# A change to a kernel

A Trainium2 kernel in Tile for eight cores. Each change is traced through the code before it is run; then its result is given, and at the end why.

## The inputs

From the reference program:

~~~python
kernel_name = 'mk_early_fusion_d1_tok_img256_r4_e97e09'
~~~

The reference program's inputs, by name, type and shape, before any split over the cores:

~~~text
x: bfloat16 [32, 1, 224, 224]
txt: bfloat16 [32, 32, 64]
L0_tok_W: bfloat16 [64, 64]
L0_tok_b: bfloat16 [64]
L0_attn_Wq: bfloat16 [64, 64]
L0_attn_bq: bfloat16 [64]
L0_attn_Wk: bfloat16 [64, 64]
L0_attn_bk: bfloat16 [64]
L0_attn_Wv: bfloat16 [64, 64]
L0_attn_bv: bfloat16 [64]
L0_ffn_router_w1: bfloat16 [64, 32]
L0_ffn_router_b1: bfloat16 [32]
L0_ffn_router_w2: bfloat16 [32, 6]
L0_ffn_router_b2: bfloat16 [6]
L0_ffn_expert_w1: bfloat16 [6, 64, 64]
L0_ffn_expert_b1: bfloat16 [6, 64]
L0_ffn_expert_w2: bfloat16 [6, 64, 64]
L0_ffn_expert_b2: bfloat16 [6, 64]
L0_ffn_expert_w3: bfloat16 [6, 64, 64]
L0_ffn_expert_b3: bfloat16 [6, 64]
~~~

## The kernel

This version passes the check below. Parts that the changes do not touch are left out, as marked.

~~~python
import random
import numpy as np
import ml_dtypes
from concourse import bass, mybir
from concourse.libnrt import PhysicalAddress, get_dma_mask_from_physical, logical_to_physical_core_id
F32 = mybir.dt.float32
BF = mybir.dt.bfloat16
ACTF = mybir.ActivationFunctionType
ALU = mybir.AluOpType
AX = mybir.AxisListType
I32 = mybir.dt.int32
ENG = mybir.EngineType
D = 64
NT = 7
TP = 117
TOK = NT * TP
TW = 832
EPS = 1e-5
BLK = ((0, 4), (4, 7))
GR = ((0, 0, 2), (0, 2, 4), (0, 4, 7), (1, 4, 7), (1, 0, 2), (1, 2, 4))
NG = len(GR)
LATE = 4
N_RANKS = 8
T_A = (50.0 / 64.0) ** 8
T_C = (20.0 / 8.0) ** 2
def input_shard_spec():
    ax = ("core_a", "core_b", "hbm")
    return {"x": (ax, None, None, None), "txt": (ax, None, None)}
class Plan:
    LAT = {"PE": 0.2, "ACT": 0.16, "DVE": 0.16, "POOL": 0.25, "DMA": 0.2}
    def __init__(self, banks=8, start=None):
        self.ops = []
        self.banks = []
        self.nb = banks
        self.start = start or {}
    def op(self, eng, fn, deps=(), alloc=None, frees=None, lag=0.0, due=None, at=0.0):
        o = dict(
            eng=eng, fn=fn, deps=[d for d in deps if d is not None], alloc=alloc, frees=frees, lag=lag, due=due,
            i=len(self.ops), succ=[], at=at, rank=0.0,
        )
        for d in o["deps"]:
            d["succ"].append(o)
        if frees is not None:
            frees["left"] += 1
        self.ops.append(o)
        return o
    def bank(self):
        self.banks.append(dict(left=0, at=None, tile=None))
        return self.banks[-1]
    def urgency(self, noise, rng):
        for o in reversed(self.ops):
            c = min(o["eng"].values())
            lf = o["due"] if o["due"] is not None else 1e3
            for u in o["succ"]:
                lf = min(lf, u["ls"] - o["lag"] - 0.16)
            o["ls"] = lf - c
            o["pr"] = o["ls"] + (rng.uniform(-noise, noise) if noise else 0.0)
    def simulate(self):
        free = {e: self.start.get(e, 0.0) for e in ("PE", "ACT", "DVE", "POOL", "DMA")}
        bank_free = [0.0] * self.nb
        todo = [len(o["deps"]) for o in self.ops]
        left = {id(b): [b["left"], 0.0] for b in self.banks}
        place, end, on, order = {}, {}, {}, []
        cand = [o for o in self.ops if not o["deps"]]
        while cand:
            best = None
            bf = min(bank_free)
            for o in cand:
                if o["alloc"] is not None and bf > 1e8:
                    continue
                for e, c in o["eng"].items():
                    t = max(free[e], o["at"])
                    for d in o["deps"]:
                        j = d["i"]
                        lat = 0.0 if on[j] == e and e in ("PE", "DMA") else 0.12 if on[j] == e else self.LAT[on[j]]
                        r = end[j] + d["lag"] + lat
                        if r > t:
                            t = r
                    if o["alloc"] is not None and bf > t:
                        t = bf
                    key = (t, o["pr"], t + c)
                    if best is None or key < best[0]:
                        best = (key, o, e, t, c)
            if best is None:
                return None
            _, o, e, t, c = best
            cand.remove(o)
            i = o["i"]
            end[i], on[i] = t + c, e
            free[e] = t + c
            order.append((t, len(order), o, e))
            if o["alloc"] is not None:
                k = min((b for b in range(self.nb) if bank_free[b] <= t), key=lambda b: bank_free[b])
                place[id(o["alloc"])] = k
                bank_free[k] = 1e9
            if o["frees"] is not None:
                f = left[id(o["frees"])]
                f[0] -= 1
                f[1] = max(f[1], t + c + self.LAT[e])
                if f[0] == 0:
                    bank_free[place[id(o["frees"])]] = f[1]
            for u in o["succ"]:
                todo[u["i"]] -= 1
                if todo[u["i"]] == 0:
                    cand.append(u)
        assert len(order) == len(self.ops)
        return max(end.values()), order, place
    def solve(self, gaps, tries, noise=1.5, seed=0):
        rng = random.Random(seed)
        best = None
        for k in range(tries):
            gap = gaps[k % len(gaps)]
            for o in self.ops:
                if o["due"] is not None:
                    o["due"] = o["rank"] * gap
            self.urgency(noise if k >= len(gaps) else 0.0, rng)
            r = self.simulate()
            if r is not None and (best is None or r[0] < best[0]):
                best = r
        return best
    def emit(self, result, bank_tile, filler=None, since=0.0):
        _, order, place = result
        busy = since
        for t, _, o, e in sorted(order, key=lambda x: (x[0], x[1])):
            if filler is not None and e == "PE":
                for _ in range(int((t - busy - 0.1) / filler[1])):
                    filler[0]()
                busy = max(busy, t + o["eng"]["PE"])
            if o["alloc"] is not None:
                o["alloc"]["tile"] = bank_tile(place[id(o["alloc"])], "ps")
            o["fn"](e)
    def inline(self, take):
        for o in self.ops:
            if o["alloc"] is not None:
                o["alloc"]["tile"] = take()
            o["fn"](next(iter(o["eng"])))
def _consts():
    eye = np.eye(128, dtype=np.float32)
    c = np.zeros((128, 256), np.float32)
    c[:64, 0:64] = c[:64, 64:128] = np.eye(64) - 1.0 / 64
    c[:64, 128:192] = c[:64, 192:256] = np.eye(64)
    one = np.zeros((128, 2), np.float32)
    one[:64, 0] = one[64:, 1] = 1.0 / 64
    tie = np.zeros((128, 12), np.float32)
    tie[96, :] = np.tile((5 - np.arange(6)) * 2e-6, 2)
    bm = np.zeros((128, 128), np.float32)
    bm[:64, :64] = bm[64:, 64:] = 1.0 / 64
    return np.concatenate([eye, c, one, tie, np.ones((128, 128)), bm], axis=1).astype(ml_dtypes.bfloat16)
def _spread():
    m = np.zeros((128, 2, 3, 2, 64), np.float32)
    for h in range(2):
        for e in range(6):
            m[64 * h + e, h, e // 2, e % 2, :] = 1.0
    return m.reshape(128, 768).astype(ml_dtypes.bfloat16)
def _peers(arm):
    rank = arm.logical % N_RANKS
    base = arm.logical - rank
    phys = [logical_to_physical_core_id(base + r, arm.node_id_4) for r in range(N_RANKS)]
    dst = PhysicalAddress.from_phys(phys[0], node_id=arm.node_id_4)
    masks = [get_dma_mask_from_physical(p, phys[0]) for p in phys]
    return rank, dst, masks
def kernel(tc, ins, outs):
# ... lines 163 to 167 left out
    mm = nc.tensor.matmul
# ... lines 169 to 173 left out
    ):
        turn = [0]
        at = {}
        def gps(name, tag="b"):
            if tag == "any":
                tag = "sbab"[turn[0] % 4]
                turn[0] += 1
            ids = {"s": (0, 1, 2), "b": (3, 4), "a": (5,), "c": (6,), "o": (7,)}[tag]
            at[tag] = at.get(tag, -1) + 1
            return bank_tile(ids[at[tag] % len(ids)], name)
        def bank_tile(i, name):
            return psum.tile([128, 512], F32, name=name, tag=f"k{i}")
        nc.scalar.preload_act_table_set("natural_log_exp_and_others")
        x_sb = dp.tile([112, 8 * 224], BF, name="x_sb")
        nc.sync.dma_start(
            out=x_sb[:],
            in_=names["x"][:, :, :, :].rearrange("b c (h p) w -> (b c h) (p w)", p=8),
        )
        cst = wp.tile([128, 654], BF, name="cst")
        ctab = nc.inline_tensor(_consts(), name="ctab")
        nc.scalar.dma_start(out=cst[:], in_=ctab[:, :])
        ident = cst[:, 0:128]
        Cm = cst[0:64, 128:192]
        CmD = cst[0:64, 128:256]
        I64 = cst[0:64, 0:64]
        I64D = cst[0:64, 256:384]
        bmean = cst[:, 526:654]
        w_qkv = wp.tile([64, 5, 64], BF, name="w_qkv")
        for j in (3, 4):
            nc.scalar.dma_start(out=w_qkv[:, j, :], in_=names["tok_W"][:, :])
        WD = w_qkv[:, 3:5, :].rearrange("d a k -> d (a k)")
        bcol = wp.tile([64, 3], BF, name="bcol")
        for j, n in enumerate(("tok_b", "attn_bv", "attn_bq")):
            nc.gpsimd.dma_start(out=bcol[:, j : j + 1], in_=names[n][:].unsqueeze(1))
        for j, n in enumerate(("attn_Wq", "attn_Wk", "attn_Wv")):
            nc.sync.dma_start(out=w_qkv[:, j, :], in_=names[n][:, :])
            if j == 1:
                txt_sb = dp.tile([128, 64], BF, name="txt_sb")
                nc.sync.dma_start(out=txt_sb[:], in_=names["txt"][:, :, :].rearrange("b n d -> (b n) d"))
        Wq, Wk, Wv = (w_qkv[:, j, :] for j in range(3))
        bds = wp.tile([128, 5, 128], BF, name="bds")
        dve.memset(bds[:], 0.0)
        wcbd, wbd, cbd, abd, wr1 = (bds[:, j, :] for j in range(5))
        xpT = dp.tile([128, 2, TW], BF, name="xpT")
        dve.memset(xpT[:], 0.0)
        epst = wp.tile([128, 1], F32, name="epst")
        dve.memset(epst[:], EPS)
        xh = [dp.tile([128, TW], BF, name=f"xh{q}") for q in range(2)]
        sqs = [dp.tile([128, TW], BF, name=f"sq{q}") for q in range(2)]
        xc = [dp.tile([128, TW], BF, name=f"xc{q}") for q in range(2)]
        V = [dp.tile([128, NT, 2, 65], BF, name=f"V{q}") for q in range(2)]
        G = [dp.tile([128, 2, TOK], BF, name=f"G{q}") for q in range(2)]
        xadd = dp.tile([128, 1], F32, name="xadd")
        nc.gpsimd.memset(xadd[:], 0.0)
        xk = [dp.tile([128, TW], BF, name=f"xk{q}") for q in range(2)]
        adj = [dp.tile([128, TOK], BF, name=f"adj{q}") for q in range(2)]
        wv2 = wp.tile([128, 128], BF, name="wv2")
        nc.gpsimd.memset(wv2[:], 0.0)
        for q in range(2):
            nc.gpsimd.memset(xh[q][:, TOK:TW], 0.0)
            nc.gpsimd.memset(xc[q][:, TOK:TW], 0.0)
            nc.gpsimd.memset(sqs[q][:, TOK:TW], 0.0)
            nc.gpsimd.memset(adj[q][:], 0.0)
            nc.gpsimd.memset(V[q][:, :, :, 64:65], 1.0)
            nc.gpsimd.memset(G[q][:], 0.0)
            if q == 0:
                w1raw = wp.tile([64, 416], BF, name="w1raw")
                nc.gpsimd.dma_start(
                    out=w1raw[:, 0:384].rearrange("d (e h) -> d e h", e=6),
                    in_=names["ffn_expert_w1"][:, :, :].rearrange("e d h -> d e h"),
                )
                nc.gpsimd.dma_start(out=w1raw[:, 384:416], in_=names["ffn_router_w1"][:, :])
        w1p = wp.tile([128, 2, 384], BF, name="w1p")
        nc.gpsimd.memset(w1p[:], 0.0)
        w2bd = wp.tile([128, 3, 128], BF, name="w2bd")
        nc.gpsimd.memset(w2bd[:], 0.0)
        wr2 = wp.tile([128, 12], BF, name="wr2")
        nc.gpsimd.memset(wr2[:], 0.0)
        b3bd = wp.tile([128, 2, 2, 64], BF, name="b3bd")
        nc.gpsimd.memset(b3bd[:], 0.0)
        b3r = wp.tile([128, 64], BF, name="b3r")
        nc.gpsimd.memset(b3r[:], 0.0)
        b2bd = wp.tile([128, 3, 130], BF, name="b2bd")
# ... lines 257 to 260 left out
        w3 = wp.tile([128, 3, 64], BF, name="w3")
# ... lines 262 to 264 left out
        b12 = wp.tile([128, 6], BF, name="b12")
# ... lines 266 to 270 left out
        br1 = wp.tile([64, 1], BF, name="br1")
# ... lines 272 to 277 left out
        def per_granule(shape, name, first=0):
            return {
                g: dp.tile([*shape, (hi - lo) * TP + 12], BF, name=f"{name}{g}")
                for g, (_, lo, hi) in enumerate(GR)
                if g >= first
            }
        P = [dp.tile([128, NT, 2, 3 * TP + 12], BF, name=f"P{j}") for j in range(2)]
# ... lines 285 to 289 left out
        wt = [dp.tile([128, 3, 2, 64], BF, name=f"wt{g}") for g in range(NG)]
# ... lines 291 to 303 left out
        spread = wp.tile([128, 2, 3, 128], BF, name="spread")
# ... lines 305 to 308 left out
        for g, (q, lo, hi) in enumerate(GR):
            mine.append(dp.tile([128, 2, (hi - lo) * 64], BF, name=f"mine{g}"))
            every.append(dp.tile([128, N_RANKS, 2 * (hi - lo) * 64], BF, name=f"every{g}"))
            nc.gpsimd.memset(mine[-1][96:128], 0.0)
        def cA(n, bias=False):
            return (0.145 if bias else 0.05) + 0.00083 * n
        def cD(n):
            return 0.125 + 0.00104 * n
        def cT(n):
            return 0.07 + 0.00104 * n
        def cS(n):
            return 0.07 + 0.00052 * n
        def cP(n):
            return 0.000513 * n
        def groups(g):
            return [(0, 2)] if GR[g][2] - GR[g][1] == 2 else [(0, 1), (1, 2)]
        def pair_view(ps, a, b, n):
            return ps[:, 0 : (b - a) * n].rearrange("k (h n) -> k h n", h=b - a)
        def pe(fn, cost, deps, bank, **kw):
            b, new = bank
            return cur[0].op({"PE": cost}, lambda e: fn(b["tile"]), deps, alloc=b if new else None, **kw)
        def ev(eng, fn, deps, bank=None, **kw):
            return cur[0].op(eng, lambda e: fn(e, bank["tile"] if bank else None), deps, frees=bank, **kw)
        def vec(fn, deps, cost, bank=None):
            return ev({"DVE": cost}, lambda e, ps: fn(ps), deps, bank)
        def take():
            return cur[0].bank()
        def add_bias(e, out, in_, b, relu=False):
            if e == "ACT":
                act(out, in_, ACTF.Relu if relu else ACTF.Identity, bias=b)
            elif relu:
                dve.tensor_scalar(out, in_, b, 0.0, op0=ALU.add, op1=ALU.max)
            else:
                dve.tensor_scalar(out, in_, b, None, op0=ALU.add)
        def copy(e, out, in_):
            if e == "ACT":
                act(out, in_, ACTF.Copy)
            else:
                dve.tensor_copy(out=out, in_=in_)
        cur = [None]
        bias = wp.tile([128, 4], F32, name="bias")
        bf = wp.tile([128, 10], F32, name="bf")
        flag = wp.tile([1, 1], I32, name="flag")
        tt, tr, ts = dve.tensor_tensor, dve.tensor_reduce, dve.tensor_scalar
        def plan_weights():
            b = take()
            def f(ps):
                mm(ps[:, 0:64], lhsT=WD, rhs=Cm, start=True, stop=True)
                mm(ps[:, 64:128], lhsT=WD, rhs=I64, start=True, stop=True)
                mm(ps[:, 128:192], lhsT=CmD, rhs=I64, start=True, stop=True)
            o = pe(f, 0.16, [], (b, True), at=3.4)
            wd = []
            for s in range(2):
                r = slice(64 * s, 64 * s + 64)
                wd.append(ev(
                    {"ACT": 0.21, "DVE": 0.265},
                    lambda e, ps, r=r: copy(e, bds[r, 0:3, r], ps[r, 0:192].rearrange("p (a b) -> p a b", a=3)), [o], b,
                ))
            b2 = take()
            def fb(ps):
                mm(ps[:, 0:1], lhsT=CmD, rhs=bcol[:, 0:1], start=True, stop=True)
                mm(ps[:, 1:2], lhsT=I64D, rhs=bcol[:, 0:1], start=True, stop=True)
                mm(ps[:, 2:3], lhsT=I64D, rhs=bcol[:, 0:1], start=True, stop=False)
                mm(ps[:, 2:3], lhsT=I64D, rhs=bcol[:, 1:2], start=False, stop=True)
            o = pe(fb, 0.1, [], (b2, True), at=4.2)
            wb = vec(lambda ps: dve.tensor_copy(out=bias[:, 0:3], in_=ps[:, 0:3]), [o], 0.07, b2)
            return wd, wb
        def plan_attn_weights():
            qkT = wp.tile([64, 3, 2, 64], BF, name="qkT")
            qD, kD, vD = (qkT[:, a].rearrange("p a b -> p (a b)") for a in range(3))
            b = take()
            def f(ps):
                mm(ps[0:64, 0:64], lhsT=Wq, rhs=I64, start=True, stop=True)
                mm(ps[0:64, 64:128], lhsT=Wk, rhs=Cm, start=True, stop=True)
                mm(ps[0:64, 128:192], lhsT=Wv, rhs=I64, start=True, stop=True)
            o = pe(f, 0.16, [], (b, True), at=5.6)
            def fc(e, ps, a0, a1):
                copy(
                    e, qkT[:, a0:a1],
                    ps[0:64, 64 * a0 : 64 * a1].rearrange("p (a b) -> p a b", b=64).unsqueeze(2).to_broadcast([64, a1 - a0, 2, 64]),
                )
            qk = ev({"ACT": 0.27, "DVE": 0.335}, lambda e, ps: fc(e, ps, 0, 2), [o], b)
            vv = ev({"ACT": 0.17, "DVE": 0.2}, lambda e, ps: fc(e, ps, 2, 3), [o], b)
            b = take()
            def f2(ps):
                mm(ps[:, 0:64], lhsT=qD, rhs=qkT[:, 1, 0, :], start=True, stop=True)
                mm(ps[:, 64:65], lhsT=kD, rhs=bcol[:, 2:3], start=True, stop=True)
            o = pe(f2, 0.08, [qk], (b, True))
            am = wp.tile([64, 3, 64], BF, name="am")
            bsq = wp.tile([64, 64], F32, name="bsq")
            rr = wp.tile([64, 2], F32, name="rr")
            rb = wp.tile([64, 2], BF, name="rb")
            ok = wp.tile([1, 2], F32, name="ok")
            a0 = vec(lambda ps: ts(am[:, 0, :], ps[0:64, 0:64], 0.125, None, op0=ALU.mult), [o], 0.131, b)
            oc = vec(lambda ps: ts(bias[:, 3:4], ps[:, 64:65], 0.125, None, op0=ALU.mult), [o], 0.07, b)
            wa = [oc]
            for s in range(2):
                r = slice(64 * s, 64 * s + 64)
                wa.append(ev(
                    {"DVE": 0.131, "ACT": 0.16},
                    lambda e, ps, r=r: act(abd[r, r], ps[r, 0:64], ACTF.Copy, scale=0.125) if e == "ACT"
                    else ts(abd[r, r], ps[r, 0:64], 0.125, None, op0=ALU.mult), [o], b,
                ))
            b = take()
            o = pe(lambda ps: mm(ps[:, 0:64], lhsT=vD, rhs=I64, start=True, stop=True), 0.06, [vv], (b, True))
            wv = []
            for s in range(2):
                r = slice(64 * s, 64 * s + 64)
                wv.append(ev({"DVE": 0.131, "ACT": 0.1}, lambda e, ps, r=r: copy(e, wv2[r, r], ps[r, 0:64]), [o], b))
            o = a0
            for k in range(2):
                b = take()
                o = pe(lambda ps, k=k: mm(ps[0:64, 0:64], lhsT=am[:, k, :], rhs=am[:, k, :], start=True, stop=True), 0.06, [o], (b, True))
                o = vec(lambda ps, k=k: dve.tensor_copy(out=am[:, k + 1, :], in_=ps[0:64, 0:64]), [o], 0.131, b)
            o = vec(lambda ps: tt(out=bsq[:], in0=am[:, 2, :], in1=am[:, 2, :], op=ALU.mult), [o], 0.135)
            o = vec(lambda ps: tr(out=rr[:, 0:1], in_=bsq[:], axis=AX.X, op=ALU.add), [o], 0.135)
            o2 = vec(lambda ps: tt(out=rr[:, 1:2], in0=bias[0:64, 3:4], in1=bias[0:64, 3:4], op=ALU.mult), [oc], 0.07)
            o = vec(lambda ps: dve.tensor_copy(out=rb[:], in_=rr[:]), [o, o2], 0.07)
            b = take()
            o = pe(lambda ps: mm(ps[:, 0:2], lhsT=cst[0:64, 398:526], rhs=rb[:], start=True, stop=True), 0.02, [o], (b, True))
            k0 = vec(lambda ps: ts(ok[:, 0:1], ps[0:1, 0:1], T_A, None, op0=ALU.is_le), [o], 0.065, b)
            k1 = vec(lambda ps: ts(ok[:, 1:2], ps[0:1, 1:2], T_C, None, op0=ALU.is_le), [o], 0.065, b)
            vec(lambda ps: tt(out=flag[:], in0=ok[:, 0:1], in1=ok[:, 1:2], op=ALU.mult), [k0, k1], 0.07)
            return wa, wv
        def plan_patches(wb):
            idv = ident[0:112, 0:112].rearrange("k (q h c) -> k q h c", q=2, h=2)
            xv = x_sb[:].rearrange("k (p w c) -> k w p c", p=8, c=8)
            xw = dp.tile([112, 28, 64], BF, name="xw")
            xwv = xw[:].rearrange("k w (p c) -> k w p c", c=8)
            res = []
            for q4 in range(4):
                sl = slice(7 * q4, 7 * q4 + 7)
                o = ev({"DVE": 0.302, "ACT": 0.467}, lambda e, ps, sl=sl: copy(e, xwv[:, sl], xv[:, sl]), [], at=3.25)
                b = take()
                def f(ps, q4=q4):
                    for i in range(NT):
                        for h in range(2):
                            mm(
                                ps[64 * h : 64 * h + 64, 56 * i : 56 * i + 56], lhsT=xw[:, 7 * q4 + i, :],
                                rhs=idv[:, :, h, :], start=True, stop=True,
                            )
                o = pe(f, 0.4, [o], (b, True))
                def g(e, ps, q4=q4):
                    ov = xpT[:, :, 0:TOK].rearrange("k q (i p) -> k i q p", p=TP)[:, :, :, 0:112]
                    ov = ov.rearrange("k i q (p r) -> k i q p r", r=4)[:, :, :, :, q4]
                    copy(e, ov, ps[:, 0:392].rearrange("k (i q p) -> k i q p", i=7, q=2))
                res.append(ev({"ACT": 0.378, "DVE": 0.473}, g, [o], b))
            b = take()
            idt = ident.rearrange("k (q h c) -> k q h c", q=2, h=2)
            def ft(ps):
                for h in range(2):
                    mm(ps[64 * h : 64 * h + 64, 0:64], lhsT=txt_sb[:], rhs=idt[:, :, h, :], start=True, stop=True)
            o = pe(ft, 0.1, [], (b, True), at=5.6)
            for q in range(2):
                def gt(ps, q=q):
                    pv = ps[:, 0:64].rearrange("k (q n) -> k q n", q=2)
                    ov = xpT[:, :, 0:TOK].rearrange("k q (i p) -> k q p i", p=TP)
                    ts(
                        ov[:, q, 112:116, :], pv[:, q, 0:28].rearrange("k (p i) -> k p i", i=7),
                        bias[:, 1:2], None, op0=ALU.subtract,
                    )
                res.append(vec(gt, [o, wb], 0.154, b))
            def gl(ps):
                pv = ps[:, 0:64].rearrange("k (q n) -> k q n", q=2)
                ov = xpT[:, :, 0:TOK].rearrange("k q (i p) -> k q p i", p=TP)
                ts(ov[:, :, 116, 0:4], pv[:, :, 28:32], bias[:, 1:2], None, op0=ALU.subtract)
            res.append(vec(gl, [o, wb], 0.133, b))
            return res
        def embed(ps, q, lo, hi, wpatch, wtxt, more):
            src = xpT[:, q, lo * TP : hi * TP].rearrange("k (i p) -> k i p", p=TP)
            dst = ps[:, 0 : (hi - lo) * TP].rearrange("k (i p) -> k i p", p=TP)
            mm(dst[:, :, 0:112], lhsT=wpatch, rhs=src[:, :, 0:112], start=True, stop=False, skip_group_check=True)
            mm(dst[:, :, 112:TP], lhsT=wtxt, rhs=src[:, :, 112:TP], start=False, stop=not more, skip_group_check=True)
        def normalize(out, x, xdep, sq, sdep, n, tag):
            r = {}
            b = take()
            o = pe(lambda ps: mm(ps[:, 0:n], lhsT=bmean, rhs=sq, start=True, stop=True), cP(n), sdep, (b, True))
            def ln(e, ps):
                r["ln"] = sp.tile([128, n], F32, name="lnv", tag=f"lnv{tag}", bufs=1)
                act(r["ln"][:], ps[:, 0:n], ACTF.Ln, bias=epst[:])
            def ex(e, ps):
                r["rs"] = sp.tile([128, n], BF, name="rs", tag=f"rs{tag}", bufs=1)
                act(r["rs"][:], r["ln"][:], ACTF.Exp, scale=-0.5)
            o = ev({"ACT": cA(n, True)}, ln, [o], b)
            o = ev({"ACT": cA(n)}, ex, [o])
            return vec(lambda ps: tt(out=out, in0=x, in1=r["rs"][:], op=ALU.mult), [o, *xdep], cS(n))
        def plan_prep(q, deps, blocks, direct):
            res = []
            for j, (lo, hi) in enumerate(blocks):
                sl = slice(lo * TP, hi * TP)
                n = (hi - lo) * TP
                b = take()
                o = pe(lambda ps, lo=lo, hi=hi: embed(ps, q, lo, hi, wcbd, cbd, False), cP(n), deps, (b, True))
                x = ev(
                    {"DVE": cD(n)} if direct else {"DVE": cD(n), "ACT": cA(n, True)},
                    lambda e, ps, sl=sl, n=n: add_bias(e, xc[q][:, sl], ps[:, 0:n], bias[:, 0:1]), [o], b,
                )
                if direct:
                    s2 = ev(
                        {"ACT": cA(n, True)},
                        lambda e, ps, sl=sl, n=n: act(sqs[q][:, sl], ps[:, 0:n], ACTF.Square, bias=bias[:, 0:1]), [o], b,
                    )
                else:
                    s2 = vec(lambda ps, sl=sl: tt(out=sqs[q][:, sl], in0=xc[q][:, sl], in1=xc[q][:, sl], op=ALU.mult), [x], cS(n))
                res.append(normalize(xh[q][:, sl], xc[q][:, sl], [x], sqs[q][:, sl], [s2], n, f"p{j}"))
            return res
        def plan_keys(q, xs, blocks):
            res = []
            for (lo, hi), x in zip(blocks, xs):
                end = slice(lo * TP, hi * TP if hi < NT else TW)
                n = (hi - lo) * TP
                def f(e, ps, end=end):
                    (nc.gpsimd if e == "POOL" else dve).tensor_scalar(xk[q][:, end], xh[q][:, end], xadd[:, 0:1], None, op0=ALU.add)
                res.append(ev({"DVE": 0.1 + 0.00026 * n, "POOL": 0.1 + 0.0029 * n}, f, [x]))
            return res
        def plan_queries(q, xs, xblocks, blocks, wdeps, guard):
            res = []
            for lo, hi in blocks:
                sl = slice(lo * TP, hi * TP)
                n = (hi - lo) * TP
                b = take()
                dep = [x for (u, v), x in zip(xblocks, xs) if u < hi and lo < v]
                def f(ps, sl=sl, n=n):
                    mm(ps[:, 0:n], lhsT=abd, rhs=xh[q][:, sl], start=True, stop=not guard)
                    if guard:
                        mm(ps[:, 0:n], lhsT=ident, rhs=adj[q][:, sl], start=False, stop=True)
                o = pe(f, cP(n * (1 + guard)), [*dep, *wdeps], (b, True))
                res.append([
                    ev(
                        {"ACT": cA(n, True), "DVE": cD(n)},
                        lambda e, ps, r=slice(64 * h, 64 * h + 64), h=h, sl=sl, n=n: add_bias(
                            e, G[q][r, h, sl], ps[r, 0:n], bias[r, 3:4]
                        ), [o], b,
                    ) for h in range(2)
                ])
            return res
        def cols(t, i):
            return t[:, i * TP : i * TP + (TP if i == 3 else 128)], TP if i == 3 else 128
        def shift(q):
            for j, (lo, hi) in enumerate(BLK):
                mx = sp.tile([128, 4, 2, 2], F32, name="mx", tag="mx")
                for i in range(lo, hi):
                    for h in range(2):
                        for c, (a, b) in enumerate(BLK):
                            ps = gps("ps_m", "any")
                            mm(
                                ps[0:TP, 0 : (b - a) * TP], lhsT=G[q][:, h, i * TP : (i + 1) * TP],
                                rhs=xh[q][:, a * TP : b * TP], start=True, stop=True,
                            )
                            n = (b - a) * TP
                            keys = [(0, n)] if c == 0 else [(0, TP - 1), (TP, 2 * TP - 1), (2 * TP, 3 * TP - 1)]
                            for z, (u, v) in enumerate(keys):
                                t = mx[0:TP, i - lo, h, c : c + 1]
                                if z == 0:
                                    dve.tensor_reduce(out=t, in_=ps[0:TP, u:v], axis=AX.X, op=ALU.max)
                                else:
                                    t2 = sp.tile([128, 1], F32, name="t2", tag="t2")
                                    dve.tensor_reduce(out=t2[0:TP], in_=ps[0:TP, u:v], axis=AX.X, op=ALU.max)
                                    dve.tensor_tensor(out=t, in0=t, in1=t2[0:TP], op=ALU.max)
                m1 = sp.tile([128, 4, 2], F32, name="mxx", tag="mxx")
                dve.tensor_reduce(out=m1[0:TP, 0 : hi - lo], in_=mx[0:TP, 0 : hi - lo], axis=AX.X, op=ALU.max)
                mw = sp.tile([128, 4, 2, 64], BF, name="mw", tag="mw")
                dve.tensor_scalar(
                    mw[0:TP, 0 : hi - lo], m1[0:TP, 0 : hi - lo].unsqueeze(3).to_broadcast([TP, hi - lo, 2, 64]),
                    -1.0 / 64, None, op0=ALU.mult,
                )
                ps = gps("ps_mb", "any")
                for i in range(hi - lo):
                    mm(
                        ps[:, i * TP : (i + 1) * TP], lhsT=mw[0:TP, i].rearrange("k h d -> k (h d)"),
                        rhs=ident[0:TP, 0:TP], start=True, stop=True,
                    )
                dve.tensor_copy(out=adj[q][:, lo * TP : hi * TP], in_=ps[:, 0 : (hi - lo) * TP])
        def plan_values(q, deps):
            res = []
            for j, (lo, hi) in enumerate(BLK):
                def f(ps, lo=lo, hi=hi):
                    for i in range(lo, hi):
                        lt, m = cols(xh[q], i)
                        mm(ps[0:m, 128 * (i - lo) : 128 * (i - lo) + 128], lhsT=lt, rhs=wv2[:], start=True, stop=True)
                def g(e, ps, lo=lo, hi=hi):
                    copy(
                        e, V[q][0:TP, lo:hi, :, 0:64],
                        ps[0:TP, 0 : 128 * (hi - lo)].rearrange("k (i h d) -> k i h d", h=2, d=64),
                    )
                b = take()
                n = 128 * (hi - lo)
                o = pe(f, cP(n), deps, (b, True))
                res.append(ev({"ACT": cA(n), "DVE": cT(n)}, g, [o], b))
            return res
# ... lines 599 to 609 left out
            def biases(e):
                nc.gpsimd.tensor_copy(out=bf[:, 0:3], in_=b12[:, 0:3])
                nc.gpsimd.tensor_scalar(bf[:, 3:6], b12[:, 3:6], -1.0, None, op0=ALU.mult)
                nc.gpsimd.tensor_copy(out=bf[0:64, 6:7], in_=br1[:])
                nc.gpsimd.tensor_copy(out=bf[:, 7:10], in_=b12[:, 3:6])
# ... lines 615 to 625 left out
            def b3(ps):
                b2f = b2bd[:].rearrange("p k c -> p (k c)")
                for k in range(3):
                    mm(ps[:, 0:64], lhsT=b2f[:, 128 * k : 128 * k + 128], rhs=w3[:, k, :], start=(k == 0), stop=(k == 2))
# ... lines 630 to 639 left out
        def plan_attention(g, kdep, gdep, vdep, prev):
# ... lines 641 to 645 left out
            for ki in range(NT):
                ex = []
                for a, b in groups(g):
                    def f(ps, ki=ki, a=a, b=b):
                        S = pair_view(ps, a, b, n)
                        for h in range(a, b):
                            mm(
                                S[:, h - a, :], lhsT=xk[q][:, ki * TP : ki * TP + 128],
                                rhs=G[q][:, h, lo * TP : hi * TP], start=True, stop=True,
                            )
                    def fe(e, ps, ki=ki, a=a, b=b):
                        act(P[g % 2][0:TP, ki, a:b, 0:n], pair_view(ps, a, b, n)[0:TP], ACTF.Exp)
# ... lines 658 to 674 left out
        def plan_post(g, ob, att, wdep, bdep):
# ... lines 676 to 680 left out
            def small(nm, shape):
                return sp.tile([128, *shape], F32, name=nm, tag=f"{nm}{g % 3}", bufs=1)
            def rd(e, O):
                r["ov"] = O[0:TP, 0 : 130 * nt].rearrange("k (h i d) -> k i h d", h=2, d=65)
                r["rd"] = small("rd", [4, 2])
                dve.reciprocal(r["rd"][0:TP, 0:nt], r["ov"][:, :, :, 64])
            def ao(e, O):
                r["ao"] = sp.tile([128, 3, 2, 64], BF, name="ao", tag=f"ao{g % 2}", bufs=1)
                dve.tensor_tensor(
                    out=r["ao"][0:TP, 0:nt], in0=r["ov"][:, :, :, 0:64],
                    in1=r["rd"][0:TP, 0:nt].unsqueeze(3).to_broadcast([TP, nt, 2, 64]), op=ALU.mult,
                )
            o = cur[0].op({"DVE": 0.11}, lambda e: rd(e, ob["tile"]), [att[-1]])
            o = ev({"DVE": cT(128 * nt)}, ao, [o], ob)
            def fh(ps):
                embed(ps, q, lo, hi, wbd, ident, True)
                for i in range(nt):
                    mm(
                        ps[:, i * TP : (i + 1) * TP], lhsT=r["ao"][0:TP, i].rearrange("k h d -> k (h d)"),
                        rhs=ident[0:TP, 0:TP], start=False, stop=True, skip_group_check=True,
                    )
# ... lines 702 to 714 left out
            def fr(ps):
                for i in range(nt):
                    mm(
                        ps[:, 12 * i : 12 * i + 12], lhsT=rh[g][0:97, i * TP : i * TP + 128], rhs=wr2[0:97, :],
                        start=True, stop=True,
                    )
            lb = take()
            o = pe(fr, 0.03 * nt, [o], (lb, True))
            def r3(nm):
                r[nm] = small(nm, [8, 6])[0:TP, 0:m]
                return r[nm]
            def r2(nm):
                r[nm] = small(nm, [8])[0:TP, 0:m]
                return r[nm]
            def bc6(ap):
                return ap.unsqueeze(2).to_broadcast([TP, m, 6])
            def logits(ps):
                return ps[0:TP, 0 : 6 * m].rearrange("k (t e) -> k t e", e=6)
            def v(fn, deps, bank=None, cost=0.1):
                return ev({"DVE": cost}, lambda e, ps: fn(ps), deps, bank)
            def x(fn, deps):
                return ev({"ACT": 0.12}, lambda e, ps: fn(ps), deps)
            o = v(lambda ps: tr(out=r2("m1"), in_=logits(ps), axis=AX.X, op=ALU.max), [o], lb)
# ... lines 738 to 760 left out
            def fw(ps):
                for i in range(nt):
                    mm(
                        ps[:, i * TP : (i + 1) * TP], lhsT=wt[g][0:TP, i].rearrange("k h e -> k (h e)"),
                        rhs=ident[0:TP, 0:TP], start=True, stop=True,
                    )
# ... lines 767 to 783 left out
                    def f1(ps, k=k, a=a, b=b):
                        v = pair_view(ps, a, b, n)
                        for h in range(a, b):
                            mm(v[:, h - a], lhsT=w1p[:, h, 128 * k : 128 * k + 128], rhs=xh2[g][:, 0:n], start=True, stop=True)
                    def e1(e, ps, k=k, a=a, b=b):
                        add_bias(e, h1[g][:, k, a:b, 0:n], pair_view(ps, a, b, n), bf[:, k : k + 1], True)
                    def f2(ps, k=k, a=a, b=b):
                        v = pair_view(ps, a, b, n)
                        for h in range(a, b):
                            mm(v[:, h - a], lhsT=w2bd[:, k, :], rhs=h1[g][:, k, h, 0:n], start=True, stop=True)
                    def e2(e, ps, k=k, a=a, b=b):
                        add_bias(e, h2r[g][:, k, a:b, 0:n], pair_view(ps, a, b, n), bf[:, 7 + k : 8 + k], True)
                    def fs(ps, k=k, a=a, b=b):
                        v = pair_view(ps, a, b, n)
                        for h in range(a, b):
                            mm(v[:, h - a], lhsT=spread[:, h, k, :], rhs=wT[g][:, 0:n], start=True, stop=True)
# ... lines 800 to 821 left out
            def fy(Y):
                b3 = b3bd[:, int(g >= LATE)].rearrange("p h d -> p (h d)")
                for i in range(nt):
# ... lines 825 to 828 left out
                    for h in range(2):
                        for k in range(3):
                            mm(
                                o[:, 64 * h : 64 * h + 64], lhsT=h2w[g][:, k, h, sl], rhs=w3[:, k, :],
                                start=False, stop=(k == 2), skip_group_check=True,
                            )
            def fm(e, Y):
                copy(
                    e, mine[g][0:TP].rearrange("p h (i d) -> p i h d", d=64),
                    Y[0:TP, 0 : 128 * nt].rearrange("p (i h d) -> p i h d", h=2, d=64),
                )
            b = take()
            o = pe(fy, cP(640 * nt), [*hw, ow, *bdep], (b, True))
            o = ev({"ACT": cA(128 * nt), "DVE": cT(128 * nt)}, fm, [o], b, due=0.0)
            o["rank"] = g - NG
        def plan_head():
            wd, wb = plan_weights()
            plan_attn_weights()
            xp = plan_patches(wb)
            for o in plan_prep(0, [*wd, *xp], BLK, True):
                o["due"] = 0.0
        def plan_main():
            xb = BLK
            k0 = plan_keys(0, [None] * len(xb), xb)
            qb0 = ((0, 2), (2, 4), (4, 7))
            g0 = plan_queries(0, [], [], qb0, [], True)
            v0 = plan_values(0, [])
            x1 = plan_prep(1, [], BLK, False)
            k1 = plan_keys(1, x1, BLK)
            qb1 = ((4, 7), (0, 4))
            g1 = plan_queries(1, x1, BLK, qb1, [], True)
            v1 = plan_values(1, x1)
            wdep, bdep = plan_ffn_weights()
            atts = []
            for g in range(NG):
                q, lo, hi = GR[g]
                kb, kk, vv, gg, qb = (BLK, k1, v1, g1, qb1) if q else (xb, k0, v0, g0, qb0)
                vdep = [vv[0 if ki < 4 else 1] for ki in range(NT)]
                kdep = [[x for (u, v), x in zip(kb, kk) if u * TP < ki * TP + 128 and ki < v] for ki in range(NT)]
                gdep = [o for (u, v), x in zip(qb, gg) if u < hi and lo < v for o in x]
                ob, att = plan_attention(g, kdep, gdep, vdep, atts[g - 2] if g > 1 else None)
                atts.append(att)
                plan_post(g, ob, att, wdep, bdep)
        def run_inline(fn):
            cur[0] = Plan()
            fn()
            cur[0].inline(lambda: gps("ps", "any"))
        def unsafe_path():
            run_inline(lambda: plan_queries(0, [], [], BLK, [], False))
            shift(0)
            run_inline(lambda: plan_queries(1, plan_prep(1, [], BLK, False), BLK, BLK, [], False))
            shift(1)
            dve.memset(xadd[:], 1.0)
        spid = nc.sync.partition_id()
        def send_all():
            for arm in tc.SwitchCoreId([ENG.Pool], n=256):
                rank, dst, masks = _peers(arm)
                for g in range(NG):
                    cc.remote_dma(
                        every[g][:, rank, :], mine[g][:].rearrange("p h f -> p (h f)"), remote_sem=cc.sems[g],
                        pid=dst.pnc, routing_id=dst.rid, dma_engine_mask=masks[rank],
                    )
                if rank == 0:
                    for g in range(NG):
                        cc.wait_inc(cc.sems[g], sum(m.bit_count() for m in masks), acquire=[every[g][:]])
        def store_all():
            ov = out[:, :, :].rearrange("(r a) t d -> r a (t d)", a=4)
            for case in tc.Switch({ENG.SP: spid}, n=N_RANKS):
                if case != 0:
                    continue
                for g, (q, lo, hi) in enumerate(GR):
                    pn = TP if lo < 4 else TP - 1
                    w = 64 * (hi - lo)
                    for h in range(2):
# ... lines 903 to 906 left out
                        )
                        nc.sync.dma_start(out=o, in_=every[g][0:pn, :, h * w : h * w + w])
        with tc.manual_schedule(engines={ENG.SP}):
            with tc.collective(
                replica_groups=[list(range(N_RANKS))], shared_outs=[e[:] for e in every], sems=NG
            ) as cc:
                every_engine = {ENG.PE, ENG.Activation, ENG.DVE, ENG.Pool}
                warm = bank_tile(7, "warm")
                head = cur[0] = Plan(7, {"PE": 2.9, "ACT": 3.0, "DVE": 1.5})
                plan_head()
                with tc.manual_schedule(engines=every_engine):
                    head.emit(
                        head.solve((0.0,), 60, 0.5), bank_tile,
                        (lambda: mm(warm[:, 0:128], lhsT=ident, rhs=ident, start=True, stop=True), 0.08), 2.9,
                    )
                unsafe = nc.values_load(flag[:], min_val=0, max_val=1) < 1
                with tc.If(unsafe, preferred_fallthrough_block=False):
                    unsafe_path()
                main = cur[0] = Plan()
                plan_main()
                with tc.manual_schedule(engines=every_engine):
                    main.emit(main.solve((5.0, 6.0, 7.0, 8.0, 9.0, 10.0), 60), bank_tile)
                send_all()
            store_all()
~~~

## The check

Each version is built for the chip and then run in the instruction-level simulator with its race detector on. The run must end, and the outputs must be finite and agree with the reference within bounds. A version can fail by a data race, a semaphore race, a deadlock, NaN or inf, wrong values, a read of memory that it has not written, or a refusal by the build. The simulator fills memory that was never written with NaN and refuses most reads of bytes that still belong to an earlier tile. Tile gives a tile its slot at its first write; tiles of one tag take their slots in the order in which the code first writes them, while other ready work may be reordered; a deadlock over slots is found when the kernel is built.

## Change 1, to the kernel above

~~~diff
--- before.py
+++ after.py
@@ -2,6 +2,7 @@
 import numpy as np
 import ml_dtypes
 from concourse import bass, mybir
+from concourse.masks import make_identity
 from concourse.libnrt import PhysicalAddress, get_dma_mask_from_physical, logical_to_physical_core_id
 F32 = mybir.dt.float32
 BF = mybir.dt.bfloat16
@@ -59,7 +60,7 @@
         free = {e: self.start.get(e, 0.0) for e in ("PE", "ACT", "DVE", "POOL", "DMA")}
         bank_free = [0.0] * self.nb
         todo = [len(o["deps"]) for o in self.ops]
-        left = {id(b): [b["left"], 0.0] for b in self.banks}
+        left = {id(b): [b["left"], 0.0, 0.0, None] for b in self.banks}
         place, end, on, order = {}, {}, {}, []
         cand = [o for o in self.ops if not o["deps"]]
         while cand:
@@ -78,6 +79,10 @@
                             t = r
                     if o["alloc"] is not None and bf > t:
                         t = bf
+                    if o["frees"] is not None:
+                        f = left[id(o["frees"])]
+                        if f[3] not in (None, e) and f[2] + 0.12 > t:
+                            t = f[2] + 0.12
                     key = (t, o["pr"], t + c)
                     if best is None or key < best[0]:
                         best = (key, o, e, t, c)
@@ -97,6 +102,7 @@
                 f = left[id(o["frees"])]
                 f[0] -= 1
                 f[1] = max(f[1], t + c + self.LAT[e])
+                f[2], f[3] = t + c, e
                 if f[0] == 0:
                     bank_free[place[id(o["frees"])]] = f[1]
             for u in o["succ"]:
@@ -189,33 +195,32 @@
             out=x_sb[:],
             in_=names["x"][:, :, :, :].rearrange("b c (h p) w -> (b c h) (p w)", p=8),
         )
+        ident = wp.tile([128, 128], BF, name="ident")
+        make_identity(nc, ident[:])
         cst = wp.tile([128, 654], BF, name="cst")
         ctab = nc.inline_tensor(_consts(), name="ctab")
-        nc.scalar.dma_start(out=cst[:], in_=ctab[:, :])
-        ident = cst[:, 0:128]
+        nc.sync.dma_start(out=cst[:, 128:654], in_=ctab[:, 128:654])
         Cm = cst[0:64, 128:192]
         CmD = cst[0:64, 128:256]
-        I64 = cst[0:64, 0:64]
+        I64 = ident[0:64, 0:64]
         I64D = cst[0:64, 256:384]
         bmean = cst[:, 526:654]
-        w_qkv = wp.tile([64, 5, 64], BF, name="w_qkv")
-        for j in (3, 4):
-            nc.scalar.dma_start(out=w_qkv[:, j, :], in_=names["tok_W"][:, :])
-        WD = w_qkv[:, 3:5, :].rearrange("d a k -> d (a k)")
+        w_qkv = wp.tile([64, 4, 64], BF, name="w_qkv")
+        for j, n in enumerate(("attn_Wq", "attn_Wk", "tok_W", "attn_Wv")):
+            nc.sync.dma_start(out=w_qkv[:, j, :], in_=names[n][:, :])
+            if j == 2:
+                txt_sb = dp.tile([128, 64], BF, name="txt_sb")
+                nc.sync.dma_start(out=txt_sb[:], in_=names["txt"][:, :, :].rearrange("b n d -> (b n) d"))
+        Wq, Wk, Wt, Wv = (w_qkv[:, j, :] for j in range(4))
         bcol = wp.tile([64, 3], BF, name="bcol")
         for j, n in enumerate(("tok_b", "attn_bv", "attn_bq")):
             nc.gpsimd.dma_start(out=bcol[:, j : j + 1], in_=names[n][:].unsqueeze(1))
-        for j, n in enumerate(("attn_Wq", "attn_Wk", "attn_Wv")):
-            nc.sync.dma_start(out=w_qkv[:, j, :], in_=names[n][:, :])
-            if j == 1:
-                txt_sb = dp.tile([128, 64], BF, name="txt_sb")
-                nc.sync.dma_start(out=txt_sb[:], in_=names["txt"][:, :, :].rearrange("b n d -> (b n) d"))
-        Wq, Wk, Wv = (w_qkv[:, j, :] for j in range(3))
         bds = wp.tile([128, 5, 128], BF, name="bds")
         dve.memset(bds[:], 0.0)
         wcbd, wbd, cbd, abd, wr1 = (bds[:, j, :] for j in range(5))
         xpT = dp.tile([128, 2, TW], BF, name="xpT")
-        dve.memset(xpT[:], 0.0)
+        dve.memset(xpT[:, :, TOK:TW], 0.0)
+        dve.memset(xpT[:, :, 0:TOK].rearrange("k q (i p) -> k q i p", p=TP)[:, :, 4:7, TP - 1 : TP], 0.0)
         epst = wp.tile([128, 1], F32, name="epst")
         dve.memset(epst[:], EPS)
         xh = [dp.tile([128, TW], BF, name=f"xh{q}") for q in range(2)]
@@ -235,7 +240,7 @@
             nc.gpsimd.memset(sqs[q][:, TOK:TW], 0.0)
             nc.gpsimd.memset(adj[q][:], 0.0)
             nc.gpsimd.memset(V[q][:, :, :, 64:65], 1.0)
-            nc.gpsimd.memset(G[q][:], 0.0)
+            (nc.gpsimd if q else dve).memset(G[q][:], 0.0)
             if q == 0:
                 w1raw = wp.tile([64, 416], BF, name="w1raw")
                 nc.gpsimd.dma_start(
@@ -353,10 +358,11 @@
         def plan_weights():
             b = take()
             def f(ps):
-                mm(ps[:, 0:64], lhsT=WD, rhs=Cm, start=True, stop=True)
-                mm(ps[:, 64:128], lhsT=WD, rhs=I64, start=True, stop=True)
+                for s in range(2):
+                    mm(ps[64 * s : 64 * s + 64, 0:64], lhsT=Wt, rhs=Cm, start=True, stop=True)
+                    mm(ps[64 * s : 64 * s + 64, 64:128], lhsT=Wt, rhs=I64, start=True, stop=True)
                 mm(ps[:, 128:192], lhsT=CmD, rhs=I64, start=True, stop=True)
-            o = pe(f, 0.16, [], (b, True), at=3.4)
+            o = pe(f, 0.2, [], (b, True), at=4.5)
             wd = []
             for s in range(2):
                 r = slice(64 * s, 64 * s + 64)
@@ -380,15 +386,16 @@
             def f(ps):
                 mm(ps[0:64, 0:64], lhsT=Wq, rhs=I64, start=True, stop=True)
                 mm(ps[0:64, 64:128], lhsT=Wk, rhs=Cm, start=True, stop=True)
-                mm(ps[0:64, 128:192], lhsT=Wv, rhs=I64, start=True, stop=True)
-            o = pe(f, 0.16, [], (b, True), at=5.6)
+            o = pe(f, 0.1, [], (b, True), at=4.0)
+            b9 = take()
+            o9 = pe(lambda ps: mm(ps[0:64, 128:192], lhsT=Wv, rhs=I64, start=True, stop=True), 0.06, [], (b9, True), at=5.5)
             def fc(e, ps, a0, a1):
                 copy(
                     e, qkT[:, a0:a1],
                     ps[0:64, 64 * a0 : 64 * a1].rearrange("p (a b) -> p a b", b=64).unsqueeze(2).to_broadcast([64, a1 - a0, 2, 64]),
                 )
             qk = ev({"ACT": 0.27, "DVE": 0.335}, lambda e, ps: fc(e, ps, 0, 2), [o], b)
-            vv = ev({"ACT": 0.17, "DVE": 0.2}, lambda e, ps: fc(e, ps, 2, 3), [o], b)
+            vv = ev({"ACT": 0.17, "DVE": 0.2}, lambda e, ps: fc(e, ps, 2, 3), [o9], b9)
             b = take()
             def f2(ps):
                 mm(ps[:, 0:64], lhsT=qD, rhs=qkT[:, 1, 0, :], start=True, stop=True)
@@ -433,21 +440,17 @@
         def plan_patches(wb):
             idv = ident[0:112, 0:112].rearrange("k (q h c) -> k q h c", q=2, h=2)
             xv = x_sb[:].rearrange("k (p w c) -> k w p c", p=8, c=8)
-            xw = dp.tile([112, 28, 64], BF, name="xw")
-            xwv = xw[:].rearrange("k w (p c) -> k w p c", c=8)
             res = []
             for q4 in range(4):
-                sl = slice(7 * q4, 7 * q4 + 7)
-                o = ev({"DVE": 0.302, "ACT": 0.467}, lambda e, ps, sl=sl: copy(e, xwv[:, sl], xv[:, sl]), [], at=3.25)
                 b = take()
                 def f(ps, q4=q4):
                     for i in range(NT):
                         for h in range(2):
                             mm(
-                                ps[64 * h : 64 * h + 64, 56 * i : 56 * i + 56], lhsT=xw[:, 7 * q4 + i, :],
+                                ps[64 * h : 64 * h + 64, 56 * i : 56 * i + 56], lhsT=xv[:, 7 * q4 + i, :, :],
                                 rhs=idv[:, :, h, :], start=True, stop=True,
                             )
-                o = pe(f, 0.4, [o], (b, True))
+                o = pe(f, 0.4, [], (b, True), at=3.4)
                 def g(e, ps, q4=q4):
                     ov = xpT[:, :, 0:TOK].rearrange("k q (i p) -> k i q p", p=TP)[:, :, :, 0:112]
                     ov = ov.rearrange("k i q (p r) -> k i q p r", r=4)[:, :, :, :, q4]
@@ -458,7 +461,7 @@
             def ft(ps):
                 for h in range(2):
                     mm(ps[64 * h : 64 * h + 64, 0:64], lhsT=txt_sb[:], rhs=idt[:, :, h, :], start=True, stop=True)
-            o = pe(ft, 0.1, [], (b, True), at=5.6)
+            o = pe(ft, 0.1, [], (b, True), at=5.0)
             for q in range(2):
                 def gt(ps, q=q):
                     pv = ps[:, 0:64].rearrange("k (q n) -> k q n", q=2)
@@ -490,9 +493,9 @@
                 r["rs"] = sp.tile([128, n], BF, name="rs", tag=f"rs{tag}", bufs=1)
                 act(r["rs"][:], r["ln"][:], ACTF.Exp, scale=-0.5)
             o = ev({"ACT": cA(n, True)}, ln, [o], b)
-            o = ev({"ACT": cA(n)}, ex, [o])
+            o = ev({"ACT": 0.095 + 0.00083 * n}, ex, [o])
             return vec(lambda ps: tt(out=out, in0=x, in1=r["rs"][:], op=ALU.mult), [o, *xdep], cS(n))
-        def plan_prep(q, deps, blocks, direct):
+        def plan_prep(q, deps, blocks):
             res = []
             for j, (lo, hi) in enumerate(blocks):
                 sl = slice(lo * TP, hi * TP)
@@ -500,16 +503,14 @@
                 b = take()
                 o = pe(lambda ps, lo=lo, hi=hi: embed(ps, q, lo, hi, wcbd, cbd, False), cP(n), deps, (b, True))
                 x = ev(
-                    {"DVE": cD(n)} if direct else {"DVE": cD(n), "ACT": cA(n, True)},
+                    {"DVE": cD(n), "ACT": cA(n, True)},
                     lambda e, ps, sl=sl, n=n: add_bias(e, xc[q][:, sl], ps[:, 0:n], bias[:, 0:1]), [o], b,
                 )
-                if direct:
-                    s2 = ev(
-                        {"ACT": cA(n, True)},
-                        lambda e, ps, sl=sl, n=n: act(sqs[q][:, sl], ps[:, 0:n], ACTF.Square, bias=bias[:, 0:1]), [o], b,
-                    )
-                else:
-                    s2 = vec(lambda ps, sl=sl: tt(out=sqs[q][:, sl], in0=xc[q][:, sl], in1=xc[q][:, sl], op=ALU.mult), [x], cS(n))
+                s2 = ev(
+                    {"DVE": cS(n), "ACT": 0.095 + 0.00083 * n},
+                    lambda e, ps, sl=sl: act(sqs[q][:, sl], xc[q][:, sl], ACTF.Square) if e == "ACT"
+                    else tt(out=sqs[q][:, sl], in0=xc[q][:, sl], in1=xc[q][:, sl], op=ALU.mult), [x],
+                )
                 res.append(normalize(xh[q][:, sl], xc[q][:, sl], [x], sqs[q][:, sl], [s2], n, f"p{j}"))
             return res
         def plan_keys(q, xs, blocks):
@@ -519,7 +520,7 @@
                 n = (hi - lo) * TP
                 def f(e, ps, end=end):
                     (nc.gpsimd if e == "POOL" else dve).tensor_scalar(xk[q][:, end], xh[q][:, end], xadd[:, 0:1], None, op0=ALU.add)
-                res.append(ev({"DVE": 0.1 + 0.00026 * n, "POOL": 0.1 + 0.0029 * n}, f, [x]))
+                res.append(ev({"DVE": 0.1 + 0.00026 * n, "POOL": 0.1 + 0.0029 * n} if q else {"DVE": 0.1 + 0.00026 * n}, f, [x]))
             return res
         def plan_queries(q, xs, xblocks, blocks, wdeps, guard):
             res = []
@@ -845,7 +846,7 @@
             wd, wb = plan_weights()
             plan_attn_weights()
             xp = plan_patches(wb)
-            for o in plan_prep(0, [*wd, *xp], BLK, True):
+            for o in plan_prep(0, [*wd, *xp], BLK):
                 o["due"] = 0.0
         def plan_main():
             xb = BLK
@@ -853,7 +854,7 @@
             qb0 = ((0, 2), (2, 4), (4, 7))
             g0 = plan_queries(0, [], [], qb0, [], True)
             v0 = plan_values(0, [])
-            x1 = plan_prep(1, [], BLK, False)
+            x1 = plan_prep(1, [], BLK)
             k1 = plan_keys(1, x1, BLK)
             qb1 = ((4, 7), (0, 4))
             g1 = plan_queries(1, x1, BLK, qb1, [], True)
@@ -876,7 +877,7 @@
         def unsafe_path():
             run_inline(lambda: plan_queries(0, [], [], BLK, [], False))
             shift(0)
-            run_inline(lambda: plan_queries(1, plan_prep(1, [], BLK, False), BLK, BLK, [], False))
+            run_inline(lambda: plan_queries(1, plan_prep(1, [], BLK), BLK, BLK, [], False))
             shift(1)
             dve.memset(xadd[:], 1.0)
         spid = nc.sync.partition_id()
@@ -912,17 +913,17 @@
             ) as cc:
                 every_engine = {ENG.PE, ENG.Activation, ENG.DVE, ENG.Pool}
                 warm = bank_tile(7, "warm")
-                head = cur[0] = Plan(7, {"PE": 2.9, "ACT": 3.0, "DVE": 1.5})
+                head = cur[0] = Plan(7, {"PE": 2.0, "ACT": 2.0, "DVE": 1.8})
                 plan_head()
                 with tc.manual_schedule(engines=every_engine):
                     head.emit(
                         head.solve((0.0,), 60, 0.5), bank_tile,
-                        (lambda: mm(warm[:, 0:128], lhsT=ident, rhs=ident, start=True, stop=True), 0.08), 2.9,
+                        (lambda: mm(warm[:, 0:128], lhsT=ident, rhs=ident, start=True, stop=True), 0.08), 2.0,
                     )
                 unsafe = nc.values_load(flag[:], min_val=0, max_val=1) < 1
                 with tc.If(unsafe, preferred_fallthrough_block=False):
                     unsafe_path()
-                main = cur[0] = Plan()
+                main = cur[0] = Plan(8, {"POOL": 9.0})
                 plan_main()
                 with tc.manual_schedule(engines=every_engine):
                     main.emit(main.solve((5.0, 6.0, 7.0, 8.0, 9.0, 10.0), 60), bank_tile)
~~~

### Trace

1. The diff, in order.
 - Import of `make_identity`.
 - `simulate`: `left` entries grow to four fields, and a reader of a bank is delayed when the last reader was on another engine.
 - `ident` becomes its own [128,128] BF tile. `cst` is loaded only in columns 128:654, and `I64` moves to `ident`.
 - `w_qkv` shrinks from 5 slots to 4, loaded on sync in the order Wq, Wk, tok_W, Wv. `WD` goes and `Wt` appears.
 - The full zero of `xpT` becomes two partial zeros.
 - `G[0]` is zeroed on DVE.
 - `plan_weights`: four 64-row matmuls replace two 128-row ones.
 - `plan_attn_weights`: the Wv product moves to a new bank, `b9`.
 - `plan_patches`: `xw` and its copies go; `lhsT` is a view of `x_sb`.
 - `normalize`: one cost number changes.
 - `plan_prep`: `direct` is removed; Square reads `xc`.
 - `plan_keys`: q=0 is DVE only.
 - Call sites, plan start times and the filler start change.

2. `simulate`. Does any reader still index a two-field entry? The uses are `f[0]`, `f[1]`, and now `f[2]`, `f[3]`; initialisation is `[b["left"], 0.0, 0.0, None]`. For a first reader `f[3]` is None, so there is no delay. For a second reader on another engine, t becomes the previous end plus 0.12. The delay only raises t, so t still lies at or after every dependency's end, and `emit` sorts by t. A producer is therefore emitted before its consumer, and a bank is taken again only at `bf <= t`, after its last reader has ended.

3. `cst` columns 0:128 are now never written. Who reads them? The layout is eye 0:128, c 128:384, one 384:386, tie 386:398, ones 398:526, bm 526:654. The printed reads are `Cm` 128:192, `CmD` 128:256, `I64D` 256:384, `cst[0:64, 398:526]` and `bmean` 526:654. All lie in the loaded range, and source and destination slices are both 526 wide. The old identity readers go through `ident` and `I64`, both rebound. Some `cst` reads may sit in omitted lines; those are not guessed at.

4. `ident`. Who writes it before the first read? `make_identity(nc, ident[:])` is traced before every matmul, and Tile orders its writer ahead of the readers, the filler with `lhsT=ident, rhs=ident` included. `ident` was a slice and is now the tile itself: `ident.rearrange("k (q h c) -> k q h c", q=2, h=2)` and `lhsT=ident` use it without `[:]`. Is a bare tile taken there? The programming model shows `rearrange` called on a tensor, but the printed kernel otherwise slices its tiles. The Trainium skill does not say. This remains a small build risk that no printed line settles.

5. Weights. j=0 Wq, j=1 Wk, j=2 tok_W, j=3 Wv matches the unpacking `Wq, Wk, Wt, Wv`. After j=2 the text load follows into its own tile. `bcol` is unchanged.

6. `xpT` coverage, since stale bytes would be NaN. Each q has 819 = 7·117 token columns.
 - Patches: q4=0 writes p=0,4,…,108 for i=0..6; q4=3 writes p=3,…,111. Together p 0..111, both q, all 128 partitions, from ps columns 0:392 = 7·2·28.
 - `gt` writes p 112..115 for 7 values of i, once per q.
 - `gl` writes p=116 for i 0..3.
 - The new memset `[:, :, 4:7, TP - 1 : TP]` writes p=116 for i 4..6, and the other one writes 819:832.
 The sum is 784 + 28 + 4 + 3 = 819, so no column is left out. Ahead of `embed`, `deps` is `[*wd, *xp]`, and the memsets are traced earlier, so Tile orders them too.

7. `plan_weights`. Does the second `start=True` on a bank destroy the first result? For s=0 rows 0:64 receive columns 0:64 and 64:128; s=1 does the same on rows 64:128; `CmD` then fills columns 128:192 on all 128 rows. The Trainium skill's PSUM page says `first_mm` clears bits, not data, and nothing here accumulates across these matmuls. Columns 0:192 are all written before `ps[r, 0:192]` is read. Both row halves equal the old duplicated-WD product. `bds[r, 0:3, r]` therefore receives the same values, and the off-diagonal blocks keep the earlier zero.

8. `plan_attn_weights`. `f` writes 0:128 of bank b, and `qk` reads `fc(e, ps, 0, 2)`, columns 0:128. `o9` writes 128:192 of `b9`, and `vv` reads `fc(e, ps, 2, 3)`, columns 128:192, with dependency `[o9]` and bank `b9`. Column and bank agree. Can one more bank jam seven? Each evacuation needs its own matmul; only the text bank also waits on `wb`, whose bank `b2` needs no later result. No closed circle appears.

9. `plan_patches`. `x_sb` has 8·224 = 1792 columns = 8·28·8, so `xv[:, 7*q4+i, :, :]` is [112, 8, 8] with steps 224 and 1. First trip w=0, middle w=14, last w=27: in range. Is a two-level free pattern legal as a stationary operand? The Trainium skill's SBUF page describes an operand as one start and step/count pairs with partitions from dim 0 alone; dim 0 is untouched here. Its TensorE page gives a 3D pattern on the DoubleRow path, though that is not this mode. The 64 elements come in the same (p, c) order as the old `xw`, so M=64 fits the output rows. The copy's wait vanishes, but the matmul now reads `x_sb` itself, whose DMA Tile orders.

10. `plan_prep`. Is `xc` complete before Square? `s2` has dependency `[x]`, and `x` writes `xc[q][:, sl]` on either engine. Bank b is now freed by `x` alone, its only reader. Square on ACT was already used by the old direct branch. Squaring the BF16 `xc` instead of the fp32 PSUM adds rounding of about 2^-9 per element, averaged by `bmean` over 64; q=1 used that form already. All call sites drop the fourth argument. In `unsafe_path`, `inline` takes the first engine, DVE, so `tt` runs there.

11. `G[0]` on DVE writes the same zeros before `plan_queries`. `plan_keys` for q=0 always takes the `dve` branch. `Plan(8, {"POOL": 9.0})` moves only Pool start times, and dependency order is still enforced; the edges behind `biases` in `plan_ffn_weights` are partly left out. The filler writes only `warm` in bank 7, while head uses banks 0..6. SBUF shrinks: `xw` was 3584 bytes, a `w_qkv` slot was 128, and `ident` adds 256.

12. Weighing. No race, stale read or jam was found. The riskiest new access is the read of `xpT` after the narrowed zeroing, closed by `[:, :, 4:7, TP - 1 : TP]` together with `gl` on `0:4`. What remains is a build refusal over the bare `ident` tile or the strided `lhsT`, neither supported by a printed rule. The forecast is that the version passes.

Verdict before the run: it passes the check (chance of passing: 77 in 100).

### Result

The version was refused by the build.

~~~text
AssertionError: matmul: the stationary operand (lhsT) lowers to [[1792, 112], [224, 8], [1, 8]], which must be a [K, M] pattern with exactly one free dimension (got 3 dims including the partition dim); slice or rearrange lhsT so its free dims merge (the compiler back end: "RHS AP can only have one free dimension")
~~~

## Trying a fix

Step 9 asked whether the two-level stationary view is legal and let it pass; step 12 kept it as a risk. In the message, `[1792, 112]` is the partition dim of `x_sb`; `[224, 8]` and `[1, 8]` are p and c of `xv[:, 7 * q4 + i, :, :]`. They cannot merge, so the packed `xw` must return.

~~~diff
--- before.py
+++ after.py
@@ -441,6 +441,10 @@
             idv = ident[0:112, 0:112].rearrange("k (q h c) -> k q h c", q=2, h=2)
             xv = x_sb[:].rearrange("k (p w c) -> k w p c", p=8, c=8)
+            xw = dp.tile([112, 28, 64], BF, name="xw")
+            xwv = xw[:].rearrange("k w (p c) -> k w p c", c=8)
             res = []
             for q4 in range(4):
+                sl = slice(7 * q4, 7 * q4 + 7)
+                o = ev({"DVE": 0.302, "ACT": 0.467}, lambda e, ps, sl=sl: copy(e, xwv[:, sl], xv[:, sl]), [], at=3.25)
                 b = take()
                 def f(ps, q4=q4):
@@ -448,8 +452,8 @@
                         for h in range(2):
                             mm(
-                                ps[64 * h : 64 * h + 64, 56 * i : 56 * i + 56], lhsT=xv[:, 7 * q4 + i, :, :],
+                                ps[64 * h : 64 * h + 64, 56 * i : 56 * i + 56], lhsT=xw[:, 7 * q4 + i, :],
                                 rhs=idv[:, :, h, :], start=True, stop=True,
                             )
-                o = pe(f, 0.4, [], (b, True), at=3.4)
+                o = pe(f, 0.4, [o], (b, True))
                 def g(e, ps, q4=q4):
                     ov = xpT[:, :, 0:TOK].rearrange("k q (i p) -> k i q p", p=TP)[:, :, :, 0:112]
~~~

Each `xw[:, 7 * q4 + i, :]` has one free dim, `[1, 64]`, and the copy writes it in the same (p, c) order before the matmul that depends on it. The four copies cover all 28 values of w. `xw` takes 3584 bytes per partition, as the passing kernel did. The other printed stationary operands have one free dim or merge into one. What stays open is a fault in the rest of the change that the refusal hid. Chance of passing: 85 in 100.

The patched version passed the check.

The run confirms that the version with `xw` builds and passes the check; it was not run on a chip. The patch cures the fault. It gives up one part of the change, the matmuls' direct read of `x_sb`, and brings back four copies and their wait. "must return" is too strong: any source that holds each w's 64 elements in one run would serve. The rest passed only together, so no other hunk is proven alone.

## Why change 1 failed

The rule that decides the case comes from the build's message: the stationary operand of a plain matmul must be a [K, M] pattern with exactly one free dimension. In a plain matmul two free dims serve only if they merge, and in `xv` the eight elements of one p end 216 elements short of the next p. Before the change the copy into `xw` protected these lines: it gathered each w's elements into one run, in (p, c) order.

On a chip. The build refuses this version, so no program exists and nothing reaches a chip.

The trace in hindsight. Step 9 went wrong. It worked out the pattern correctly, "[112, 8, 8] with steps 224 and 1", and asked whether it is legal as a stationary operand. It then leaned on the SBUF page's general start and step/count form and on a 3D pattern of the DoubleRow path, which it conceded is another mode. Neither settles how many free dims a plain matmul's `lhsT` may have, yet the step went on to order and shape. Step 12 ranked the strided `lhsT` below a pass.

The printed code gave a warning. The `xw` that the change removes made each `lhsT` contiguous at the price of four copies, and the other printed `lhsT` operands have one free dim or are merged with a rearrange such as `"k h d -> k (h d)"`.

The worry in steps 4 and 12 about the bare `ident` tile was unfounded: the patched version keeps it and passes.

To carry over. When a change feeds a plain matmul's `lhsT` from a sliced or rearranged view, as when it deletes a staging copy, write out the view's step/count pairs and check that its free dims merge into one, which the message requires.
